# A change to a kernel

A Trainium2 kernel in Tile for eight cores. Each change is traced through the code before it is run; then its result is given, and at the end why.

## The inputs

From the reference program:

~~~python
kernel_name = 'mk_vit_tower_d1_tok_img512_r4_b5b8f3'
~~~

The reference program's inputs, by name, type and shape, before any split over the cores:

~~~text
x: bfloat16 [64, 112, 112, 3]
L0_tok_conv_w: bfloat16 [16, 16, 15, 128]
L0_tok_conv_b: bfloat16 [128]
L0_tok_gamma: bfloat16 [128]
L0_tok_beta: bfloat16 [128]
L0_tok_dense_w: bfloat16 [128, 128]
L0_tok_dense_b: bfloat16 [128]
L0_attn_gamma: bfloat16 [128]
L0_attn_w_qkv: bfloat16 [128, 1536]
L0_attn_w_out: bfloat16 [512, 128]
L0_ffn_Wg: bfloat16 [128, 8]
L0_ffn_W1: bfloat16 [8, 128, 512]
L0_ffn_b1: bfloat16 [8, 512]
L0_ffn_W2: bfloat16 [8, 512, 128]
L0_ffn_b2: bfloat16 [8, 128]
~~~

## The kernel

This version passes the check below. Lines that stand in the diff are not repeated here, as marked.

~~~python
import numpy as np
import ml_dtypes
import concourse.tile as tile
from concourse import mybir
ACT = mybir.ActivationFunctionType
ALU = mybir.AluOpType
AX = mybir.AxisListType
BF = mybir.dt.bfloat16
F32 = mybir.dt.float32
NIMG, GRID, D = 8, 7, 128
NT = GRID * GRID
TOK = NIMG * NT
NP = 4
PT = 2 * NT
W = 336
def input_shard_spec():
    return {"x": (("core_a", "core_b", "hbm"), None, None, None)}
def _bf(a):
    return np.asarray(a, dtype=np.float32).astype(ml_dtypes.bfloat16)
def _consts():
    def k(a, b):
        return a * 16 + b
    shift = np.zeros((128, 7, 128), np.float32)
    for a in range(8):
        for b in range(16):
            m = k(a, b)
            shift[m, 0, m] = 1
            if b + 1 < 16:
                shift[k(a, b + 1), 1, m] = 1
            if b - 1 >= 0:
                shift[k(a, b - 1), 2, m] = 1
            if a + 1 < 8:
                shift[k(a + 1, b), 3, m] = 1
            if a - 1 >= 0:
                shift[k(a - 1, b), 4, m] = 1
    for b in range(16):
        shift[k(0, b), 5, k(7, b)] = 1
        shift[k(7, b), 6, k(0, b)] = 1
    bord = np.zeros((128, 4, 32), np.float32)
    for b in range(16):
        bord[k(0, b), 0, b] = 1
        bord[k(7, b), 1, b] = 1
    for a in range(8):
# ... lines 44 to 61 stand in the diff
            for r in range(32):
                q = r if H == 0 else 24 + r
                ok = (q % 7 != 0) if g == 0 else (q % 7 != 6)
                mask[64 * H + 32 * g + r, 0] = 1.0 if ok else 0.0
    onehot = np.zeros((64, 8, 64), np.float32)
    for h in range(8):
        onehot[h, h, :] = 1.0
    oh = np.zeros((128, 512), np.float32)
    oh[0:64] = onehot.reshape(64, 512)
    oh[64:128] = onehot.reshape(64, 512)
# ... lines 72 to 77 stand in the diff
    wide_d = nc.inline_tensor(wide_np, name="c_wide")
    cs_d = nc.inline_tensor(cs_np, name="c_cs")
    mask_d = nc.inline_tensor(mask_np, name="c_mask")
    out = outs[0]
    with (
        tc.sbuf_pool(name="const", bufs=1) as cp,
# ... lines 84 to 170 stand in the diff
                mm = [(bm[0], chan(0, 3)) if g == 0 else (bm[1], chan(1, 4)),
                      (bm[2], chan(g, 1)), (bm[3], chan(g, 2))]
                for i, (l, r) in enumerate(mm):
# ... lines 174 to 380 stand in the diff
            dd = wp.tile([PT, 1], F32, name="dd")
            nc.vector.tensor_tensor(dd[:], m8[:, 1:2], m8[:, 0:1], op=ALU.subtract)
            th = wp.tile([PT, 1], F32, name="th")
            nc.scalar.activation(th[:], dd[:], ACT.Tanh, scale=0.5)
# ... lines 385 to 419 stand in the diff
~~~

## The check

Each version is built for the chip and then run in the instruction-level simulator with its race detector on. The run must end, and the outputs must be finite and agree with the reference within bounds. A version can fail by a data race, a semaphore race, a deadlock, NaN or inf, wrong values, a read of memory that it has not written, or a refusal by the build. The simulator fills memory that was never written with NaN and refuses most reads of bytes that still belong to an earlier tile. Tile gives a tile its slot at its first write; tiles of one tag take their slots in the order in which the code first writes them, while other ready work may be reordered; a deadlock over slots is found when the kernel is built.

## Change 1, to the kernel above

~~~diff
--- before.py
+++ after.py
@@ -44,18 +44,18 @@
         bord[k(a, 0), 2, 16 + a] = 1
         bord[k(a, 15), 3, 24 + a] = 1
     cen = np.eye(128) - 1.0 / 128
-    wide = np.concatenate([shift.reshape(128, -1), bord.reshape(128, -1), cen], axis=1)
+    drop = np.eye(128)
+    drop[127, :] = -1.0
+    drop[127, 127] = 0.0
+    wide = np.concatenate([shift.reshape(128, -1), bord.reshape(128, -1), cen, drop], axis=1)
     pos = np.arange(NT, dtype=np.float64)
     inv = 1.0 / 10000.0 ** (np.arange(0, 64, 2, dtype=np.float64) / 64)
     fr = np.repeat(pos[:, None] * inv[None, :], 2, axis=-1)
     cos, sin = np.cos(fr).T, np.sin(fr).T
-    cs = np.zeros((128, 2, 2, PT), np.float32)
+    cs = np.zeros((128, 2, 4, NT), np.float32)
     for h in range(2):
-        for i in range(2):
-            cs[64 * h:64 * h + 64, 0, 0, NT * i:NT * i + NT] = cos * 0.125
-            cs[64 * h:64 * h + 64, 0, 1, NT * i:NT * i + NT] = sin * 0.125
-            cs[64 * h:64 * h + 64, 1, 0, NT * i:NT * i + NT] = cos
-            cs[64 * h:64 * h + 64, 1, 1, NT * i:NT * i + NT] = sin
+        cs[64 * h:64 * h + 64, 0] = cos[:, None, :]
+        cs[64 * h:64 * h + 64, 1] = sin[:, None, :]
     mask = np.zeros((128, 1), np.float32)
     for H in range(2):
         for g in range(2):
@@ -72,6 +72,7 @@
     return _bf(wide), _bf(np.concatenate([cs.reshape(128, -1), oh], axis=1)), mask
 def kernel(tc: tile.TileContext, ins: dict, outs: list) -> None:
     nc = tc.nc
+    HT = 2 * PT
     pre = "L0_"
     x, conv_w = ins["x"], ins[pre + "tok_conv_w"]
     wide_np, cs_np, mask_np = _consts()
@@ -84,87 +85,143 @@
         tc.sbuf_pool(name="work", bufs=2) as wp,
         tc.psum_pool(name="ps", bufs=1) as pp,
     ):
-        wide = cp.tile([128, 7 * 128 + 128 + 128], BF, name="wide")
+        def mmt(shape, name, dt=F32):
+            return pp.tile(shape, dt, name=name, tag="mm", bufs=3)
+        def big(shape, name, dt=F32):
+            return pp.tile(shape, dt, name=name, tag="u", bufs=2)
+        warm = cp.tile([128, 512], BF, name="warm")
+        nc.vector.memset(warm[:], 0.0)
+        X = cp.tile([128, 10, W], BF, name="X")
+        nc.vector.memset(X[0:32, 0, :], 0.0)
+        nc.vector.memset(X[96:128, 0, :], 0.0)
+        xq = x[:, :, :, :].rearrange("i h w c -> (i h) (w c)").rearrange("(q r) c -> q r c", r=16)
+        wide = cp.tile([128, 10 * 128], BF, name="wide")
         nc.sync.dma_start(out=wide[:], in_=wide_d[:, :])
+        for H in range(2):
+            q0 = 24 * H
+            nc.scalar.dma_start(out=X[64 * H:64 * H + 32, 1:9, :], in_=xq[q0:q0 + 32, 0:8, :])
+            nc.sync.dma_start(out=X[64 * H + 32:64 * H + 64, 1:9, :], in_=xq[q0:q0 + 32, 8:16, :])
+        nc.gpsimd.dma_start(out=X[1:32, 0, :], in_=xq[0:31, 15, :])
+        nc.gpsimd.dma_start(out=X[64:96, 0, :], in_=xq[23:55, 15, :])
+        nc.gpsimd.dma_start(out=X[32:64, 0, :], in_=xq[1:33, 0, :])
+        nc.gpsimd.dma_start(out=X[96:127, 0, :], in_=xq[25:56, 0, :])
+        mask = cp.tile([128, 1], F32, name="mask")
+        nc.gpsimd.dma_start(out=mask[:], in_=mask_d[:, :])
         wn = cp.tile([128, 2, 1920], BF, name="wn")
         cw = conv_w[:, :, :, :].rearrange("(h a) b c d -> (a b) h (c d)", h=2)
-        X = cp.tile([128, 10, W], BF, name="X")
-        xr = x[:, :, :, :].rearrange("i h w c -> (i h) (w c)")
-        def xrows(q0, nq, r0, nr):
-            a = xr[16 * q0 + r0:16 * q0 + r0 + nr, :]
-            return bass_rows(xr, q0, nq, r0, nr)
-        def bass_rows(ap, q0, nq, r0, nr):
-            base = 16 * q0 + r0
-            full = ap.rearrange("(q r) c -> q r c", r=16)
-            s = r0
-            if 0 <= s and s + nr <= 16:
-                return full[q0:q0 + nq, s:s + nr, :]
-            raise ValueError
-        nc.sync.dma_start(out=wn[:, 0, :], in_=cw[:, 0, :])
-        nc.scalar.dma_start(out=wn[:, 1, :], in_=cw[:, 1, :])
-        nc.vector.memset(X[0:32, 0, :], 0.0)
-        nc.vector.memset(X[96:128, 0, :], 0.0)
-        for H in range(2):
-            q0 = 24 * H
-            nc.sync.dma_start(out=X[64 * H:64 * H + 32, 1:9, :], in_=bass_rows(xr, q0, 32, 0, 8))
-            nc.scalar.dma_start(out=X[64 * H + 32:64 * H + 64, 1:9, :], in_=bass_rows(xr, q0, 32, 8, 8))
-        nc.gpsimd.dma_start(out=X[1:32, 0, :], in_=bass_rows(xr, 0, 31, 15, 1)[:, 0, :])
-        nc.gpsimd.dma_start(out=X[64:96, 0, :], in_=bass_rows(xr, 23, 32, 15, 1)[:, 0, :])
-        nc.gpsimd.dma_start(out=X[32:64, 0, :], in_=bass_rows(xr, 1, 32, 0, 1)[:, 0, :])
-        nc.gpsimd.dma_start(out=X[96:127, 0, :], in_=bass_rows(xr, 25, 31, 0, 1)[:, 0, :])
-        mask = cp.tile([128, 1], F32, name="mask")
-        nc.gpsimd.dma_start(out=mask[:], in_=mask_d[:, :])
-        csoh = cp.tile([128, 2 * 2 * PT + 512], BF, name="csoh")
-        nc.sync.dma_start(out=csoh[:], in_=cs_d[:, :])
-        CS = csoh[:, 0:4 * PT].rearrange("p (k r t) -> p k r t", k=2, r=2)
-        OH = csoh[:, 4 * PT:].rearrange("p (h m) -> p h m", h=8)
-        def col(name, src, dt=BF, n=128):
+        for s in range(5):
+            eng = nc.scalar if s % 2 == 0 else nc.sync
+            eng.dma_start(out=wn[:, :, 384 * s:384 * s + 384], in_=cw[:, :, 384 * s:384 * s + 384])
+        def col(name, src, dt=BF):
             t = cp.tile([128, 1], dt, name=name)
             nc.gpsimd.dma_start(out=t[:], in_=src)
             return t
         cb_c = col("cb_c", ins[pre + "tok_conv_b"][:].unsqueeze(1))
         ga_c = col("ga_c", ins[pre + "tok_gamma"][:].unsqueeze(1))
         be_c = col("be_c", ins[pre + "tok_beta"][:].unsqueeze(1))
-        gq_c = col("gq_c", ins[pre + "attn_gamma"][:].unsqueeze(1))
         dw = cp.tile([128, 128], BF, name="dw")
         nc.sync.dma_start(out=dw[:], in_=ins[pre + "tok_dense_w"][:, :])
+        wq = cp.tile([128, 1536], BF, name="wq")
+        nc.scalar.dma_start(out=wq[:], in_=ins[pre + "attn_w_qkv"][:, :])
+        csoh = cp.tile([128, 2 * HT + 512], BF, name="csoh")
+        nc.sync.dma_start(out=csoh[:], in_=cs_d[:, :])
+        OH = csoh[:, 2 * HT:].rearrange("p (h m) -> p h m", h=8)
         db = cp.tile([1, 128], BF, name="db")
         nc.gpsimd.dma_start(out=db[:], in_=ins[pre + "tok_dense_b"][:].unsqueeze(0))
-        wq = cp.tile([128, 1536], BF, name="wq")
-        nc.sync.dma_start(out=wq[:], in_=ins[pre + "attn_w_qkv"][:, :])
+        gq_c = col("gq_c", ins[pre + "attn_gamma"][:].unsqueeze(1))
+        w1n = cp.tile([128, 8, 512], BF, name="w1n")
+        w1 = cp.tile([128, 8, 512], BF, name="w1")
+        w1s = ins[pre + "ffn_W1"][:, :, :].rearrange("e d f -> d e f")
+        nc.sync.dma_start(out=w1n[:, 0:4], in_=w1s[:, 0:4])
         wo = cp.tile([128, 4, 128], BF, name="wo")
-        nc.scalar.dma_start(out=wo[:], in_=ins[pre + "attn_w_out"][:, :].rearrange("(m p) d -> p m d", p=128))
+        nc.sync.dma_start(out=wo[:], in_=ins[pre + "attn_w_out"][:, :].rearrange("(m p) d -> p m d", p=128))
+        nc.sync.dma_start(out=w1n[:, 4:8], in_=w1s[:, 4:8])
         wg = cp.tile([128, 8], BF, name="wg")
         nc.gpsimd.dma_start(out=wg[:], in_=ins[pre + "ffn_Wg"][:, :])
         b2 = cp.tile([8, 128], BF, name="b2")
         nc.gpsimd.dma_start(out=b2[:], in_=ins[pre + "ffn_b2"][:, :])
-        w1n = cp.tile([128, 8, 512], BF, name="w1n")
-        nc.sync.dma_start(out=w1n[:], in_=ins[pre + "ffn_W1"][:, :, :].rearrange("e d f -> d e f"))
-        w1l = cp.tile([128, 8, 512], BF, name="w1l")
-        nc.sync.dma_start(out=w1l[0:127], in_=ins[pre + "ffn_W1"][:, 127, :].partition_broadcast(127))
-        w2 = cp.tile([128, 32, 128], BF, name="w2")
-        nc.sync.dma_start(
-            out=w2[:], in_=ins[pre + "ffn_W2"][:, :, :].rearrange("e (k p) d -> p (e k) d", p=128))
+        nc.gpsimd.dma_start(
+            out=w1[127:128].rearrange("p e f -> p (e f)"),
+            in_=ins[pre + "ffn_b1"][:, :].rearrange("e f -> (e f)").unsqueeze(0))
+        w2 = cp.tile([128, 8, 2, 256], BF, name="w2")
+        w2s = ins[pre + "ffn_W2"][:, :, :].rearrange("e (h p k) d -> p e h (k d)", h=2, k=2)
+        nc.sync.dma_start(out=w2[:, 0:4], in_=w2s[:, 0:4])
+        nc.sync.dma_start(out=w2[:, 4:8], in_=w2s[:, 4:8])
         ident = wide[:, 0:128]
         sh = [wide[:, 128 * i:128 * i + 128] for i in range(7)]
         bm = [wide[:, 896 + 32 * i:896 + 32 * i + 32] for i in range(4)]
         cen = wide[:, 1024:1152]
+        drop = wide[:, 1152:1280]
+        XB = cp.tile([128, 7, 3, 32], BF, name="XB")
+        nc.gpsimd.memset(XB[:], 0.0)
+        ones = cp.tile([128, 128], BF, name="ones")
+        nc.gpsimd.memset(ones[:], 1.0)
+        twos = cp.tile([8, 128], BF, name="twos")
+        nc.gpsimd.memset(twos[:], 2.0)
+        mhalf = cp.tile([128, 2], F32, name="mhalf")
+        nc.gpsimd.memset(mhalf[:], -0.5)
+        xnT, qk, mT, wi, va = [], [], [], [], []
+        for H in range(2):
+            t = cp.tile([128, 212], BF, name=f"xnT{H}")
+            nc.gpsimd.memset(t[:, HT:], 0.0)
+            xnT.append(t)
+            t = cp.tile([128, 8, 212], BF, name=f"qk{H}")
+            nc.gpsimd.memset(t[:, :, HT:], 0.0)
+            qk.append(t)
+        for p in range(NP):
+            t = cp.tile([128, 128], BF, name=f"mT{p}")
+            nc.gpsimd.memset(t[:], 0.0)
+            mT.append(t)
+            t = cp.tile([PT, 2, 128], BF, name=f"wi{p}")
+            nc.gpsimd.memset(t[:, :, 127:128], 1.0)
+            wi.append(t)
+            t = cp.tile([128, 8, 65], BF, name=f"v{p}")
+            nc.gpsimd.memset(t[:, :, 64:65], 1.0)
+            va.append(t)
+        ps = big([128, 512], "ps_warm")
+        for i in range(9):
+            nc.tensor.matmul(ps[:], lhsT=warm[:, 0:128], rhs=warm[:], start=True, stop=True)
+        XJ = cp.tile([128, 7, 8, 48], BF, name="XJ")
+        xm = X[:, 1:9, :].rearrange("p a (j e) -> p j a e", j=7)
+        nc.vector.tensor_copy(XJ[:, 0:4], xm[:, 0:4])
+        nc.vector.tensor_copy(XJ[:, 4:7], xm[:, 4:7])
+        nc.vector.tensor_scalar(
+            XB[:, :, :, 0:16], X[:, 0, :].rearrange("p (j b c) -> p j c b", j=7, b=16),
+            mask[:, 0:1], None, op0=ALU.mult)
+        xj = XJ[:].rearrange("p j a (b c) -> p a j b c", c=3)
+        for c in range(3):
+            nc.gpsimd.tensor_copy(XB[:, 1:7, c, 16:24], xj[:, :, 0:6, 15, c].rearrange("p a j -> p j a"))
+            nc.gpsimd.tensor_copy(XB[:, 0:6, c, 24:32], xj[:, :, 1:7, 0, c].rearrange("p a j -> p j a"))
+        XT = cp.tile([128, 4, 7, 128], BF, name="XT")
+        for kt in range(4):
+            rows = 128 if kt < 3 else 96
+            tp = big([128, 7, 128], "ps_xt", BF)
+            for j in range(7):
+                src = (XJ[:, j].rearrange("p a (b c) -> p (a b) c", c=3)[:, :, kt] if kt < 3
+                       else XB[:, j].rearrange("p c b -> p (c b)"))
+                nc.tensor.transpose(tp[0:rows, j, :], src, ident)
+            if kt % 2 == 0:
+                nc.vector.tensor_copy(XT[0:rows, kt], tp[0:rows])
+            else:
+                nc.scalar.copy(XT[0:rows, kt], tp[0:rows])
         def chan(h, s):
             return wn[:, h, 384 * s:384 * s + 384]
         we = cp.tile([128, 2, 3, 128], BF, name="we")
-        for h in range(2):
-            ps = pp.tile([128, 384], F32, name="ps_we", tag="mm", bufs=3)
-            mm = [(sh[0], chan(h, 0)), (sh[1], chan(h, 1)), (sh[2], chan(h, 2)),
-                  (sh[3], chan(h, 3)), (sh[4], chan(h, 4)),
-                  (sh[5], chan(1, 3)) if h == 0 else (sh[6], chan(0, 4))]
-            for i, (l, r) in enumerate(mm):
-                nc.tensor.matmul(ps[:], lhsT=l, rhs=r, start=(i == 0), stop=(i == 5))
-            if h == 0:
-                nc.scalar.copy(we[:, h].rearrange("p c d -> p (c d)"), ps[:])
-            else:
-                nc.vector.tensor_copy(we[:, h].rearrange("p c d -> p (c d)"), ps[:])
+        psw = [mmt([128, 384], f"ps_we{h}") for h in range(2)]
+        for s in range(5):
+            for h in range(2):
+                mm = [(sh[s], chan(h, s))]
+                if h == 0 and s == 3:
+                    mm.append((sh[5], chan(1, 3)))
+                if h == 1 and s == 4:
+                    mm.append((sh[6], chan(0, 4)))
+                for i, (l, r) in enumerate(mm):
+                    nc.tensor.matmul(psw[h][:], lhsT=l, rhs=r, start=(s == 0 and i == 0),
+                                     stop=(s == 4 and i == len(mm) - 1))
+        nc.scalar.copy(we[:, 0].rearrange("p c d -> p (c d)"), psw[0][:])
+        nc.vector.tensor_copy(we[:, 1].rearrange("p c d -> p (c d)"), psw[1][:])
         wb = cp.tile([96, 2, 128], BF, name="wb")
-        ps = pp.tile([128, 2, 128], F32, name="ps_wb", tag="mm", bufs=3)
+        ps = mmt([128, 2, 128], "ps_wb")
         for g in range(2):
             for c in range(3):
                 o = ps[32 * c:32 * c + 32, g, :]
@@ -174,207 +231,185 @@
                     nc.tensor.matmul(o, lhsT=l, rhs=r[:, 128 * c:128 * c + 128],
                                      start=(i == 0), stop=(i == 2), tile_position=(0, 32 * c))
         nc.vector.tensor_copy(wb[:], ps[0:96])
-        XB = cp.tile([128, 7, 3, 32], BF, name="XB")
-        nc.gpsimd.memset(XB[:], 0.0)
-        nc.vector.tensor_scalar(
-            XB[:, :, :, 0:16], X[:, 0, :].rearrange("p (j b c) -> p j c b", j=7, b=16),
-            mask[:, 0:1], None, op0=ALU.mult)
-        XJ = cp.tile([128, 7, 8, 48], BF, name="XJ")
-        xm = X[:, 1:9, :].rearrange("p a (j e) -> p j a e", j=7)
-        nc.vector.tensor_copy(XJ[:, 0:4], xm[:, 0:4])
-        nc.scalar.copy(XJ[:, 4:7], xm[:, 4:7])
-        xj = XJ[:].rearrange("p j a (b c) -> p a j b c", c=3)
-        for c in range(3):
-            nc.gpsimd.tensor_copy(XB[:, 1:7, c, 16:24], xj[:, :, 0:6, 15, c].rearrange("p a j -> p j a"))
-            nc.gpsimd.tensor_copy(XB[:, 0:6, c, 24:32], xj[:, :, 1:7, 0, c].rearrange("p a j -> p j a"))
-        XT = cp.tile([128, 8, TOK], BF, name="XT")
-        for kt in range(4):
-            rows = 128 if kt < 3 else 96
-            tp = pp.tile([128, 7, 128], BF, name="ps_xt", tag="tp", bufs=2)
-            for j in range(7):
-                src = XJ[:, j].rearrange("p a (b c) -> p (a b) c", c=3)[:, :, kt] if kt < 3 else XB[:, j].rearrange("p c b -> p (c b)")
-                nc.tensor.transpose(tp[0:rows, j, :], src, ident)
-            for H in range(2):
-                v = tp[0:rows, :, 64 * H:64 * H + 64].rearrange("p j (g q) -> p g j q", g=2)
-                v = v[:, :, :, 4 * H:4 * H + 28]
-                for g in range(2):
-                    ki = g * 3 + kt if kt < 3 else 6 + g
-                    o = XT[0:rows, ki, 196 * H:196 * H + 196].rearrange("p (q j) -> p j q", j=7)
-                    if (kt + g) % 2 == 0:
-                        nc.vector.tensor_copy(o, v[:, g])
-                    else:
-                        nc.scalar.copy(o, v[:, g])
+        yT = cp.tile([128, TOK], BF, name="yT")
+        ysq = cp.tile([128, TOK], BF, name="ysq")
+        for H in range(2):
+            ps = mmt([128, 196], "ps_y")
+            for n, kt in enumerate((0, 1, 2, 4, 5, 6, 3, 7)):
+                g, c = kt // 4, kt % 4
+                a = 68 * H + 32 * g
+                if c < 3:
+                    l, r = we[:, g, c, :], XT[:, c, :, a:a + 28]
+                else:
+                    l, r = wb[:, g, :], XT[0:96, 3, :, a:a + 28]
+                nc.tensor.matmul(ps[:], lhsT=l, rhs=r.rearrange("p j q -> p q j"), start=(n == 0), stop=(n == 7))
+            sl = slice(196 * H, 196 * H + 196)
+            nc.vector.tensor_scalar(yT[:, sl], ps[:], cb_c[:, 0:1], None, op0=ALU.add)
+            nc.scalar.activation(ysq[:, sl], ps[:], ACT.Square, bias=cb_c[:, 0:1])
         gd = cp.tile([128, 128], BF, name="gd")
         nc.gpsimd.tensor_scalar(gd[:], dw[:], ga_c[:, 0:1], None, op0=ALU.mult)
         gc = cp.tile([128, 129], BF, name="gc")
-        ps = pp.tile([128, 128], F32, name="ps_gc", tag="mm", bufs=3)
+        ps = mmt([128, 128], "ps_gc")
         nc.tensor.matmul(ps[:], lhsT=cen, rhs=gd[:], start=True, stop=True)
         nc.vector.tensor_copy(gc[:, 0:128], ps[:])
         nc.vector.memset(gc[:, 128:129], 1.0 / 128)
-        ones = cp.tile([128, 128], BF, name="ones")
-        nc.gpsimd.memset(ones[:], 1.0)
         beb = cp.tile([128, 128], BF, name="beb")
         nc.gpsimd.tensor_scalar(beb[:], ones[:], be_c[:, 0:1], None, op0=ALU.mult)
-        ps = pp.tile([128, 128], F32, name="ps_bias", tag="mm", bufs=3)
+        ps = mmt([128, 128], "ps_bias")
         nc.tensor.matmul(ps[:], lhsT=beb[:], rhs=dw[:], start=True, stop=False)
         nc.tensor.matmul(ps[:], lhsT=ones[0:1, :], rhs=db[:], start=False, stop=True)
         biasB = cp.tile([128, 128], F32, name="biasB")
         nc.vector.tensor_copy(biasB[:], ps[:])
-        twos = cp.tile([8, 128], BF, name="twos")
-        nc.gpsimd.memset(twos[:], 2.0)
-        ps = pp.tile([128, 128], F32, name="ps_b2", tag="mm", bufs=3)
+        wr = cp.tile([128, 512, 2], BF, name="wr")
+        wv2 = wq[:, 0:1024].rearrange("p (i two) -> p i two", two=2)
+        nc.vector.tensor_scalar(wr[:, :, 0], wv2[:, :, 1], -1.0, None, op0=ALU.mult)
+        nc.vector.tensor_copy(wr[:, :, 1], wv2[:, :, 0])
+        wrf = wr[:].rearrange("p i two -> p (i two)")
+        ps = mmt([128, 128], "ps_b2")
         nc.tensor.matmul(ps[:], lhsT=twos[:], rhs=b2[:], start=True, stop=True)
         b2B = cp.tile([128, 128], F32, name="b2B")
         nc.vector.tensor_copy(b2B[:], ps[:])
-        wp_q = cp.tile([128, 1536], BF, name="wp_q")
-        nc.vector.tensor_scalar(wp_q[:], wq[:], gq_c[:, 0:1], None, op0=ALU.mult)
-        wr = cp.tile([128, 512, 2], BF, name="wr")
-        wv2 = wp_q[:, 0:1024].rearrange("p (i two) -> p i two", two=2)
-        nc.gpsimd.tensor_scalar(wr[:, :, 0], wv2[:, :, 1], -1.0, None, op0=ALU.mult)
-        nc.gpsimd.tensor_copy(wr[:, :, 1], wv2[:, :, 0])
-        wrf = wr[:].rearrange("p i two -> p (i two)")
-        w1 = cp.tile([128, 8, 512], BF, name="w1")
-        for e in range(8):
-            nc.gpsimd.tensor_tensor(w1[0:127, e], w1n[0:127, e], w1l[0:127, e], op=ALU.subtract)
-        nc.gpsimd.dma_start(
-            out=w1[127:128].rearrange("p e f -> p (e f)"),
-            in_=ins[pre + "ffn_b1"][:, :].rearrange("e f -> (e f)").unsqueeze(0))
-        w1f = w1[:].rearrange("p e f -> p (e f)")
-        mhalf = cp.tile([128, 1], F32, name="mhalf")
-        nc.gpsimd.memset(mhalf[:], -0.5)
         res = cp.tile([PT, NP, 128], BF, name="res")
-        yT = cp.tile([128, TOK], BF, name="yT")
-        ysq = cp.tile([128, TOK], BF, name="ysq")
-        for H in range(2):
-            ps = pp.tile([128, 196], F32, name="ps_y", tag="mm", bufs=3)
-            for kt in range(8):
-                if kt < 6:
-                    l = we[:, kt // 3, kt % 3, :]
-                    r = XT[:, kt, 196 * H:196 * H + 196]
-                else:
-                    l, r = wb[:, kt - 6, :], XT[0:96, kt, 196 * H:196 * H + 196]
-                nc.tensor.matmul(ps[:], lhsT=l, rhs=r, start=(kt == 0), stop=(kt == 7))
-            sl = slice(196 * H, 196 * H + 196)
-            nc.vector.tensor_scalar(yT[:, sl], ps[:], cb_c[:, 0:1], None, op0=ALU.add)
-            nc.gpsimd.tensor_tensor(ysq[:, sl], yT[:, sl], yT[:, sl], op=ALU.mult)
-        def ln_scale(v_ap, eps, floor, tag):
-            t = wp.tile([PT, 1], F32, name="lnv_" + tag)
-            s = wp.tile([PT, 1], F32, name="lns_" + tag)
-            if floor:
-                nc.vector.tensor_scalar(t[:], v_ap, eps, 1e-16 / 128, op0=ALU.add, op1=ALU.mult)
-                nc.vector.tensor_tensor(t[:], t[:], v_ap, op=ALU.max)
-            else:
-                nc.vector.tensor_scalar(t[:], v_ap, eps, None, op0=ALU.add)
-            nc.gpsimd.tensor_tensor(s[:], t[:], mhalf[0:PT, :], op=ALU.pow)
+        def rsq(t, tag):
+            n = t.shape[1]
+            s = wp.tile([PT, n], F32, name="lns_" + tag)
+            nc.gpsimd.tensor_tensor(s[:], t[:], mhalf[0:PT, 0:n], op=ALU.pow)
             return s
-        def ln_stats(h, tag):
-            st = wp.tile([PT, 6], F32, name="bst_" + tag)
-            mv = wp.tile([PT, 2], F32, name="bmv_" + tag)
-            nc.vector.bn_stats(st[:], h[:])
-            nc.vector.bn_aggr(mv[:], st[:])
-            return mv
-        for p in range(NP):
-            ts = slice(PT * p, PT * p + PT)
-            ps = pp.tile([128, 132], F32, name="ps_h0", tag="mm", bufs=3)
-            nc.tensor.matmul(ps[0:PT, 0:129], lhsT=yT[:, ts], rhs=gc[:], start=True, stop=True)
-            nc.tensor.matmul(ps[0:PT, 129:130], lhsT=ysq[:, ts], rhs=gc[:, 128:129], start=True, stop=True)
-            st = wp.tile([PT, 2], F32, name="st1")
-            nc.vector.tensor_copy(st[:], ps[0:PT, 128:130])
-            va = wp.tile([PT, 1], F32, name="va1")
-            nc.vector.tensor_tensor(va[:], st[:, 0:1], st[:, 0:1], op=ALU.mult)
-            nc.vector.tensor_tensor(va[:], st[:, 1:2], va[:], op=ALU.subtract)
-            s1 = ln_scale(va[:], 1e-3, False, "a")
-            h0 = wp.tile([PT, 128], F32, name="h0")
-            nc.vector.scalar_tensor_tensor(h0[:], ps[0:PT, 0:128], s1[:, 0:1], biasB[0:PT, :],
-                                           op0=ALU.mult, op1=ALU.add)
-            mv = ln_stats(h0, "b")
-            s2 = ln_scale(mv[:, 1:2], 1e-5, True, "b")
-            xn = wp.tile([PT, 128], BF, name="xn")
-            nc.vector.tensor_scalar(xn[:], h0[:], mv[:, 0:1], s2[:, 0:1], op0=ALU.subtract, op1=ALU.mult)
-            tp = pp.tile([128, PT], BF, name="ps_xn", tag="tp", bufs=2)
-            nc.tensor.transpose(tp[:], xn[:], ident[0:PT, 0:PT])
-            xnT = wp.tile([128, 128], BF, name="xnT")
-            nc.gpsimd.memset(xnT[:, PT:], 0.0)
-            nc.vector.tensor_copy(xnT[:, 0:PT], tp[:])
-            qk = wp.tile([128, 8, 128], BF, name="qk")
-            nc.gpsimd.memset(qk[:, :, PT:], 0.0)
-            for b in range(4):
-                ps = pp.tile([128, 2, 2, PT], F32, name="ps_qk", tag="mm", bufs=3)
+        H0, H1, WT, EX = {}, {}, {}, {}
+        def norm(H):
+            ps = mmt([128, 2, 132], "ps_h0")
+            for j in range(2):
+                ts = slice(PT * (2 * H + j), PT * (2 * H + j) + PT)
+                nc.tensor.matmul(ps[0:PT, j, 0:129], lhsT=yT[:, ts], rhs=gc[:], start=True, stop=True)
+                nc.tensor.matmul(ps[0:PT, j, 129:130], lhsT=ysq[:, ts], rhs=gc[:, 128:129], start=True, stop=True)
+            st = wp.tile([PT, 2, 2], F32, name="st1")
+            nc.vector.tensor_copy(st[:], ps[0:PT, :, 128:130])
+            nv = wp.tile([PT, 2], F32, name="nv1")
+            nc.vector.tensor_tensor(nv[:], st[:, :, 0], st[:, :, 0], op=ALU.mult)
+            nc.vector.scalar_tensor_tensor(nv[:], st[:, :, 1], 1e-3, nv[:], op0=ALU.add, op1=ALU.subtract)
+            s1 = rsq(nv, "a")
+            h0 = wp.tile([PT, 2, 128], F32, name="h0")
+            mv = wp.tile([PT, 2, 2], F32, name="bmv_b")
+            for j in range(2):
+                nc.vector.scalar_tensor_tensor(h0[:, j], ps[0:PT, j, 0:128], s1[:, j:j + 1], biasB[0:PT, :],
+                                               op0=ALU.mult, op1=ALU.add)
+                H0[2 * H + j] = h0[:, j]
+            for j in range(2):
+                bs = wp.tile([PT, 6], F32, name="bst_b")
+                nc.vector.bn_stats(bs[:], h0[:, j])
+                nc.vector.bn_aggr(mv[:, j], bs[:])
+            t = wp.tile([PT, 2], F32, name="lnv_b")
+            nc.vector.tensor_scalar(t[:], mv[:, :, 1], 1e-5, 1e-16 / 128, op0=ALU.add, op1=ALU.mult)
+            nc.vector.tensor_tensor(t[:], t[:], mv[:, :, 1], op=ALU.max)
+            s2 = rsq(t, "b")
+            xn = wp.tile([PT, 2, 128], BF, name="xn")
+            tp = mmt([128, 2, PT], "ps_xn", BF)
+            for j in range(2):
+                nc.vector.tensor_scalar(xn[:, j], h0[:, j], mv[:, j, 0:1], s2[:, j:j + 1],
+                                        op0=ALU.subtract, op1=ALU.mult)
+                nc.tensor.transpose(tp[:, j], xn[:, j], ident[0:PT, 0:PT])
+            nc.vector.tensor_scalar(xnT[H][:, 0:HT], tp[:].rearrange("p j t -> p (j t)"), gq_c[:, 0:1], None,
+                                    op0=ALU.mult)
+        def project(H):
+            for b in (0, 2, 1, 3):
+                ps = big([128, 2, 512], "ps_qk")
                 for i in range(2):
                     m = 2 * b + i
-                    for r, wt in enumerate((wp_q, None)):
-                        l = wp_q[:, 128 * m:128 * m + 128] if r == 0 else wrf[:, 128 * m:128 * m + 128]
-                        nc.tensor.matmul(ps[:, i, r, :], lhsT=l, rhs=xnT[:, 0:PT], start=True, stop=True)
-                tm = wp.tile([128, 2, 2, PT], BF, name="tm", bufs=3)
-                cs = CS[:, b // 2].rearrange("p r t -> p (r t)").unsqueeze(1).to_broadcast([128, 2, 2 * PT])
-                nc.vector.tensor_tensor(tm[:].rearrange("p i r t -> p i (r t)"),
-                                        ps[:].rearrange("p i r t -> p i (r t)"), cs, op=ALU.mult)
-                nc.gpsimd.tensor_tensor(qk[:, 2 * b:2 * b + 2, 0:PT], tm[:, :, 0, :], tm[:, :, 1, :], op=ALU.add)
-            ps = pp.tile([128, 512], F32, name="ps_v", tag="mm", bufs=3)
-            for i in range(2):
-                nc.tensor.matmul(ps[64 * i:64 * i + 64, :], lhsT=xnT[:, NT * i:NT * i + 64],
-                                 rhs=wp_q[:, 1024:1536], start=True, stop=True, tile_position=(0, 64 * i))
-            v = wp.tile([128, 512], BF, name="v")
-            nc.scalar.copy(v[:], ps[:])
-            mx = wp.tile([128, 2, 4], BF, name="mx")
+                    for r in range(2):
+                        l = wq[:, 128 * m:128 * m + 128] if r == 0 else wrf[:, 128 * m:128 * m + 128]
+                        nc.tensor.matmul(ps[:, i, HT * r:HT * r + HT], lhsT=l, rhs=xnT[H][:, 0:HT],
+                                         start=True, stop=True)
+                tm = wp.tile([128, 2, 2, HT], BF, name="tm", bufs=4)
+                cs = csoh[:, 0:2 * HT].unsqueeze(1).to_broadcast([128, 2, 2 * HT])
+                src = ps[:, :, 0:2 * HT]
+                if (b, H) not in ((0, 0), (3, 0), (3, 1)):
+                    raw = wp.tile([128, 2, 2 * HT], BF, name="raw", bufs=3)
+                    nc.scalar.copy(raw[:], src)
+                    src = raw[:]
+                nc.vector.tensor_tensor(tm[:].rearrange("p i r t -> p i (r t)"), src, cs, op=ALU.mult)
+                eng = nc.vector if b == 3 else nc.gpsimd
+                eng.tensor_tensor(qk[H][:, 2 * b:2 * b + 2, 0:HT], tm[:, :, 0, :], tm[:, :, 1, :], op=ALU.add)
+            for j in range(2):
+                ps = mmt([128, 512], "ps_v")
+                for i in range(2):
+                    t0 = PT * j + NT * i
+                    nc.tensor.matmul(ps[64 * i:64 * i + 64, :], lhsT=xnT[H][:, t0:t0 + 64],
+                                     rhs=wq[:, 1024:1536], start=True, stop=True, tile_position=(0, 64 * i))
+                nc.scalar.copy(va[2 * H + j][:, :, 0:64], ps[:].rearrange("p (h d) -> p h d", h=8))
+        def scores(p):
+            H, t0 = p // 2, PT * (p % 2)
+            mx = wp.tile([128, 8], BF, name="mx")
             for r in range(2):
-                ps = pp.tile([128, 4, NT], F32, name="ps_s", tag="mm", bufs=3)
-                for i in range(2):
-                    for m in range(4):
-                        q = qk[64 * r:64 * r + 64, m, NT * i:NT * i + 64]
-                        k = qk[64 * r:64 * r + 64, 4 + m, NT * i:NT * i + NT]
+                ps = mmt([128, 4, NT], "ps_s")
+                for m in range(4):
+                    for i in range(2):
+                        a = t0 + NT * i
+                        q = qk[H][64 * r:64 * r + 64, m, a:a + 64]
+                        k = qk[H][64 * r:64 * r + 64, 4 + m, a:a + NT]
                         nc.tensor.matmul(ps[64 * i:64 * i + 64, m, :], lhsT=q, rhs=k, start=True, stop=True,
                                          tile_position=(64 * r, 64 * i))
-                nc.vector.tensor_reduce(mx[:, r, :], ps[:], axis=AX.X, op=ALU.max, negate=True)
-            tp = pp.tile([128, 128], BF, name="ps_mx", tag="tp", bufs=2)
-            nc.tensor.transpose(tp[0:8, :], mx[:].rearrange("p r m -> p (r m)"), ident)
-            mT = wp.tile([128, 128], BF, name="mT")
-            nc.gpsimd.memset(mT[:], 0.0)
-            nc.vector.tensor_copy(mT[0:8, :], tp[0:8, :])
-            nc.vector.tensor_copy(mT[64:72, :], tp[0:8, :])
-            ex = wp.tile([128, 2, 4, NT], BF, name="ex")
+                nc.vector.tensor_reduce(mx[:, 4 * r:4 * r + 4], ps[:], axis=AX.X, op=ALU.max, negate=True)
+            tp = mmt([128, 128], "ps_mx", BF)
+            nc.tensor.transpose(tp[0:8, :], mx[:], ident)
+            nc.vector.tensor_copy(mT[p][0:8, :], tp[0:8, :])
+            nc.vector.tensor_copy(mT[p][64:72, :], tp[0:8, :])
+            ex = wp.tile([128, 2, 4 * NT], BF, name="ex", bufs=4)
             for r in range(2):
-                ps = pp.tile([128, 4, NT], F32, name="ps_st", tag="mm", bufs=3)
-                for i in range(2):
-                    for m in range(4):
-                        q = qk[64 * r:64 * r + 64, m, NT * i:NT * i + NT]
-                        k = qk[64 * r:64 * r + 64, 4 + m, NT * i:NT * i + 64]
+                ps = mmt([128, 4, NT], "ps_st")
+                for m in range(4):
+                    for i in range(2):
+                        a = t0 + NT * i
+                        q = qk[H][64 * r:64 * r + 64, m, a:a + NT]
+                        k = qk[H][64 * r:64 * r + 64, 4 + m, a:a + 64]
                         o = ps[64 * i:64 * i + 64, m, :]
                         nc.tensor.matmul(o, lhsT=k, rhs=q, start=True, stop=False, tile_position=(64 * r, 64 * i))
                         nc.tensor.matmul(o, lhsT=OH[64 * r:64 * r + 64, 4 * r + m, :],
-                                         rhs=mT[64 * r:64 * r + 64, 64 * i:64 * i + NT],
+                                         rhs=mT[p][64 * r:64 * r + 64, 64 * i:64 * i + NT],
                                          start=False, stop=True, tile_position=(64 * r, 64 * i))
-                nc.scalar.activation(ex[:, r], ps[:], ACT.Exp)
-            oT = wp.tile([128, 4, PT], BF, name="oT")
-            for i in range(2):
-                ps = pp.tile([128, 2, 4, NT], F32, name="ps_o", tag="mm", bufs=3)
-                kp = slice(64 * i, 64 * i + NT)
-                for m in range(4):
-                    for r in range(2):
-                        e = ex[kp, r, m, :]
-                        h = 2 * m + r
-                        nc.tensor.matmul(ps[64 * r:64 * r + 64, 0, m, :], lhsT=v[kp, 64 * h:64 * h + 64], rhs=e,
-                                         start=True, stop=True, tile_position=(64 * i, 64 * r))
-                        nc.tensor.matmul(ps[64 * r:64 * r + 64, 1, m, :], lhsT=ones[kp, 0:64], rhs=e,
-                                         start=True, stop=True, tile_position=(64 * i, 64 * r))
-                rc = wp.tile([128, 4, NT], F32, name="rc")
-                nc.vector.reciprocal(rc[:], ps[:, 1])
-                nc.vector.tensor_tensor(oT[:, :, NT * i:NT * i + NT], ps[:, 0], rc[:], op=ALU.mult)
-            ps = pp.tile([128, 128], F32, name="ps_h1", tag="mm", bufs=3)
+                nc.scalar.activation(ex[:, r], ps[:].rearrange("p m t -> p (m t)"), ACT.Exp, scale=0.125)
+            EX[p] = ex
+        def attend(p):
+            h0, ex = H0[p], EX[p]
+            rc = wp.tile([128, 2, 4], F32, name="rc")
+            o = wp.tile([128, 8, 64], BF, name="o")
+            for f in range(2):
+                ps = mmt([128, 4, 65], "ps_o")
+                for hh in range(4):
+                    h = 4 * f + hh
+                    m, r = h // 2, h % 2
+                    for i in range(2):
+                        kp = slice(64 * i, 64 * i + NT)
+                        nc.tensor.matmul(ps[64 * i:64 * i + NT, hh, :], lhsT=ex[kp, r, NT * m:NT * m + NT],
+                                         rhs=va[p][kp, h, :], start=True, stop=True, tile_position=(64 * i, 64 * i))
+                nc.vector.reciprocal(rc[:, f], ps[:, :, 64])
+                nc.vector.tensor_tensor(o[:, 4 * f:4 * f + 4], ps[:, :, 0:64],
+                                        rc[:, f].unsqueeze(2).to_broadcast([128, 4, 64]), op=ALU.mult)
+            tp = mmt([128, 4, 128], "ps_oT", BF)
             for m in range(4):
-                nc.tensor.matmul(ps[0:PT, :], lhsT=oT[:, m, :], rhs=wo[:, m, :], start=(m == 0), stop=(m == 3))
+                nc.tensor.transpose(tp[:, m], o[:, 2 * m:2 * m + 2].rearrange("p h d -> p (h d)"), ident)
+            oT = wp.tile([128, 4, 2, NT], BF, name="oT")
+            nc.vector.tensor_copy(oT[:], tp[:].rearrange("p m (i q) -> p m i q", i=2)[:, :, :, 0:NT])
+            ps = mmt([128, 128], "ps_h1")
+            for m in range(4):
+                nc.tensor.matmul(ps[0:PT, :], lhsT=oT[:, m].rearrange("p i q -> p (i q)"), rhs=wo[:, m, :],
+                                 start=(m == 0), stop=(m == 3))
             h1 = wp.tile([PT, 128], F32, name="h1", bufs=4)
-            nc.vector.tensor_tensor(h1[:], ps[0:PT, :], h0[:], op=ALU.add)
-            mv = ln_stats(h1, "c")
-            s3 = ln_scale(mv[:, 1:2], 1e-5, False, "c")
+            nc.vector.tensor_tensor(h1[:], ps[0:PT, :], h0, op=ALU.add)
+            mv = wp.tile([PT, 2], F32, name="bmv_c")
+            bs = wp.tile([PT, 6], F32, name="bst_c")
+            nc.vector.bn_stats(bs[:], h1[:])
+            nc.vector.bn_aggr(mv[:], bs[:])
+            t = wp.tile([PT, 1], F32, name="lnv_c")
+            nc.vector.tensor_scalar(t[:], mv[:, 1:2], 1e-5, None, op0=ALU.add)
+            s3 = rsq(t, "c")
             x2 = wp.tile([PT, 128], BF, name="x2")
             nc.vector.tensor_scalar(x2[:], h1[:], mv[:, 0:1], s3[:, 0:1], op0=ALU.subtract, op1=ALU.mult)
             nc.gpsimd.tensor_tensor(h1[:], h1[:], b2B[0:PT, :], op=ALU.add)
-            tp = pp.tile([128, PT], BF, name="ps_x2", tag="tp", bufs=2)
+            tp = mmt([128, PT], "ps_x2", BF)
             nc.tensor.transpose(tp[:], x2[:], ident[0:PT, 0:PT])
             x2T = wp.tile([128, PT], BF, name="x2T")
             nc.vector.tensor_copy(x2T[:], tp[:])
-            ps = pp.tile([128, 8], F32, name="ps_lg", tag="mm", bufs=3)
+            ps = mmt([128, 8], "ps_lg")
             nc.tensor.matmul(ps[0:PT, :], lhsT=x2T[:], rhs=wg[:], start=True, stop=True)
             m8 = wp.tile([PT, 8], F32, name="m8")
             nc.vector.max(m8[:], ps[0:PT, :])
@@ -385,35 +420,82 @@
             pr = wp.tile([PT, 2], F32, name="pr")
             nc.vector.tensor_scalar(pr[:, 0:1], th[:], -0.5, 0.5, op0=ALU.mult, op1=ALU.add)
             nc.vector.tensor_scalar(pr[:, 1:2], th[:], 0.5, 0.5, op0=ALU.mult, op1=ALU.add)
-            wi = wp.tile([PT, 2, 128], BF, name="wi")
-            nc.gpsimd.memset(wi[:, :, 127:128], 1.0)
-            tp = pp.tile([128, 2, 128], BF, name="ps_wi", tag="tp", bufs=2)
+            tp = mmt([128, 2, 128], "ps_wi", BF)
             for i in range(2):
-                nc.vector.tensor_scalar(wi[:, i, 0:127], x2[:, 0:127], pr[:, i:i + 1], None, op0=ALU.mult)
-                nc.tensor.transpose(tp[:, i, 0:PT], wi[:, i, :], ident[0:PT, 0:PT])
-            wT = wp.tile([128, 2, PT], BF, name="wT")
+                nc.vector.tensor_scalar(wi[p][:, i, 0:127], x2[:, 0:127], pr[:, i:i + 1], None, op0=ALU.mult)
+                nc.tensor.transpose(tp[:, i, 0:PT], wi[p][:, i, :], ident[0:PT, 0:PT])
+            wT = wp.tile([128, 2, PT], BF, name="wT", bufs=4)
             nc.vector.tensor_copy(wT[:], tp[:, :, 0:PT])
+            H1[p] = h1
+            WT[p] = wT
+        def ffn(p):
+            last = p == NP - 1
             acc = pp.tile([128, 128], F32, name="ps_acc", tag="acc", bufs=1)
-            for f in range(16):
-                u = pp.tile([128, 2, 2, PT], F32, name="ps_u", tag="u", bufs=2)
-                for s in range(2):
-                    ft = 2 * f + s
-                    nc.tensor.matmul(u[:, s].rearrange("p i t -> p (i t)"), lhsT=w1f[:, 128 * ft:128 * ft + 128],
-                                     rhs=wT[:].rearrange("p i t -> p (i t)"), start=True, stop=True)
-                g = wp.tile([128, 2, 2, PT], BF, name="g", bufs=3)
-                nc.scalar.activation(g[:].rearrange("p s i t -> p (s i t)"),
-                                     u[:].rearrange("p s i t -> p (s i t)"), ACT.Gelu)
-                for s in range(2):
-                    ft = 2 * f + s
-                    for i in range(2):
-                        nc.tensor.matmul(acc[0:PT, :], lhsT=g[:, s, i, :], rhs=w2[:, ft, :],
-                                         start=(ft == 0 and i == 0), stop=(ft == 31 and i == 1))
-            nc.vector.tensor_tensor(res[:, p, :], acc[0:PT, :], h1[:], op=ALU.add)
-        every = cp.tile([PT, 8, NP * 128], BF, name="every")
-        with tc.collective(replica_groups=[list(range(8))], shared_outs=[every[:]], sems=1) as cc:
-            (recv,) = cc.sems
-            inc = cc.remote_dma_broadcast_einops(
-                every[:], res[:].rearrange("p c d -> p (c d)"), remote_sem=recv, repeat="R p f -> S p R f")
-            cc.wait_inc(recv, inc, acquire=[every[:]])
-        o = out[:, :, :].rearrange("b n d -> (b n) d").rearrange("(r c p) d -> p (r c) d", p=PT, c=NP)
-        nc.sync.dma_start(out=o, in_=every[:].rearrange("p r (c d) -> p (r c) d", c=NP))
+            rhs = WT[p][:].rearrange("p i t -> p (i t)")
+            for e in range(8):
+                u = big([128, 2, 512], "ps_u")
+                for s in range(4):
+                    hh, k = s // 2, s % 2
+                    nc.tensor.matmul(u[:, hh, 2 * PT * k:2 * PT * k + 2 * PT],
+                                     lhsT=w1[:, e, 256 * hh + k:256 * hh + 256:2], rhs=rhs, start=True, stop=True)
+                g = wp.tile([128, 2, 2, 2, PT], BF, name="g", bufs=4)
+                nc.scalar.activation(g[:].rearrange("p h k i t -> p h (k i t)"), u[:, :, 0:4 * PT], ACT.Gelu)
+                n = 2
+                if e % 8 in (1, 4, 6) or e % 8 in (0, 3):
+                    gs = wp.tile([128, 2, 2, 1, PT], BF, name="gs", bufs=4)
+                    eng = nc.gpsimd if e % 8 in (1, 4, 6) and not (last and e == 6) else nc.vector
+                    gv = g[:].rearrange("p h k i t -> p (h k) i t")
+                    eng.tensor_tensor(gs[:].rearrange("p h k i t -> p (h k i) t"), gv[:, :, 0], gv[:, :, 1],
+                                      op=ALU.add)
+                    g, n = gs, 1
+                for s in range(4):
+                    hh, k = s // 2, s % 2
+                    w = w2[:, e, hh, 128 * k:128 * k + 128]
+                    for i in range(n):
+                        first, stop = e == 0 and s == 0 and i == 0, e == 7 and s == 3 and i == n - 1
+                        if last:
+                            nc.tensor.matmul(acc[0:PT, :], lhsT=g[:, hh, k, i, :], rhs=w, start=first, stop=stop)
+                        else:
+                            nc.tensor.matmul(acc[:, 0:PT], lhsT=w, rhs=g[:, hh, k, i, :], start=first, stop=stop)
+            if last:
+                nc.vector.tensor_tensor(res[:, p, :], acc[0:PT, :], H1[p][:], op=ALU.add)
+            else:
+                aT = wp.tile([128, PT], BF, name="aT")
+                nc.vector.tensor_copy(aT[:], acc[:, 0:PT])
+                tp = mmt([128, 128], "ps_aT", BF)
+                nc.tensor.transpose(tp[0:PT, :], aT[:], ident)
+                nc.vector.tensor_tensor(res[:, p, :], tp[0:PT, :], H1[p][:], op=ALU.add)
+        def gather(p0, p1):
+            n = p1 - p0
+            every = cp.tile([PT, 8, n * 128], BF, name=f"every{p0}")
+            with tc.collective(replica_groups=[list(range(8))], shared_outs=[every[:]], sems=1) as cc:
+                (recv,) = cc.sems
+                inc = cc.remote_dma_broadcast_einops(
+                    every[:], res[:, p0:p1, :].rearrange("p c d -> p (c d)"), remote_sem=recv,
+                    repeat="R p f -> S p R f")
+                cc.wait_inc(recv, inc, acquire=[every[:]])
+            o = out[:, :, :].rearrange("b n d -> (b n) d").rearrange("(r c p) d -> p r c d", p=PT, c=NP)
+            for r in range(0, 8, 4):
+                eng = nc.sync if r == 0 else nc.scalar
+                for c in range(n):
+                    eng.dma_start(out=o[:, r:r + 4, p0 + c, :], in_=every[:, r:r + 4, 128 * c:128 * c + 128])
+        norm(0)
+        norm(1)
+        project(0)
+        scores(0)
+        scores(1)
+        project(1)
+        attend(0)
+        scores(2)
+        scores(3)
+        for e in range(8):
+            ps = mmt([128, 512], "ps_w1")
+            nc.tensor.matmul(ps[:], lhsT=drop, rhs=w1n[:, e], start=True, stop=True)
+            nc.scalar.copy(w1[0:127, e], ps[0:127])
+        for p in range(1, NP):
+            attend(p)
+        for p in range(NP):
+            ffn(p)
+            if p == 2:
+                gather(0, 3)
+        gather(3, 4)
~~~

### Trace

1. The hunks, in order.
 - `_consts`: `drop` is added to `wide` (10*128 columns), and `cs` becomes [128,2,4,49] without the 0.125.
 - Head of the kernel: helpers `mmt` (tag "mm", 3 slots) and `big` (tag "u", 2 slots); loads reordered; `w1l` gone; `w2` in a new layout; pads of `xnT`, `qk`, `mT`, `wi` and `va` set once.
 - Convolution: `XT` shrinks to four blocks, `psw` is accumulated s-major, and `ysq` moves to ScalarE.
 - Per-pair body: split into `norm`, `project`, `scores`, `attend`, `ffn` and `gather`; `ps_o` is transposed in meaning, with token rows and 65 columns.
 - Tail: two gathers and a fixed call order.

2. PSUM space. Tag "mm" has as its largest tile [128,512] F32 = 2048 bytes, one bank, so 3 banks. Tag "u" has [128,2,512] F32 = 4096 bytes, two banks, so 4 banks. `acc` takes 1. The sum is 8, which is exactly the file, and the old "tp" tag is gone. No matmul output crosses a bank: in `ps_qk`, `HT * r + HT` ends at 392 of 512; in `ps_u`, `2 * PT * k + 2 * PT` ends at 392. It fits.

3. Constants. `wide` is 896 + 128 + 128 + 128 = 1280 columns, matching `10 * 128`. `cs.reshape(128, -1)` is 392 and `oh` 512, giving 904 = `2 * HT + 512`. The lost 0.125 comes back as `scale=0.125` in the Exp, and the max is taken of the same unscaled scores. `drop` as lhsT gives row m = w1n[m] - w1n[127] for m < 127, the old subtraction; row 127 of `w1` comes from the DMA, and `w1[0:127, e]` leaves it alone. Agrees.

4. Convolution slices. With `a = 68 * H + 32 * g`, the starts are 0, 32, 68 and 100, each plus 28; the last ends at 128. The old form was 64H + 32g + 4H, the same. The `kt` list pairs 3 and 7 with `wb` and the others with `we[:, g, c]`. Rows 96..127 of `XT[:, 3]` are never written and `XT[0:96, 3]` never reads them. In `psw`, h=0 starts only at s=0 and stops at s=4; h=1 has two matmuls at s=4 and stops on the second. The two groups sit in separate slots, thus separate banks, so one group's start does not clear the other's bits.

5. Does any read of `qk` or `xnT` pass the written width? Largest start is 98 + 49 = 147, plus 64 = 211, below 212; columns 196..211 are zeroed by the memsets, and 0..195 are written by `project` and `norm`. Closed by `memset(t[:, :, HT:], 0.0)`.

6. FFN layout. `w2s` uses f = 256h + 2p + k; `w1[:, e, 256 * hh + k:256 * hh + 256:2]` has 128 columns with the same f. `gs` sums over i, after which n = 1. For pairs 0..2 the accumulator is [d, token], copied to `aT` and transposed back into `tp[0:PT, :]`. Only `acc[:, 0:PT]` is read there. Consistent.

7. Tiles kept across functions: `h0` has 2 slots, each for two pairs, and `norm` runs twice; `ex`, `wT` and `h1` have 4 for four pairs. No tile is displaced before its use, so no slot cycle shows. `acc` with one slot is read by VectorE before the next pair's first write, a plain wait.

8. PSUM tiles read over all 128 partitions: which writes cover them? `ps_v`: `ps[64 * i:64 * i + 64, :]` for i = 0, 1 covers 0..127. `ps_s`: lhsT is `a:a + 64`, output `64 * i:64 * i + 64`, all covered. `ps_st`: lhsT is k of 64 columns, all covered. `ps_mx` is read at rows 0..7, all written by the transpose. These close.

9. The same question for `ps_o`. The write is `nc.tensor.matmul(ps[64 * i:64 * i + NT, hh, :], lhsT=ex[kp, r, NT * m:NT * m + NT], rhs=va[p][kp, h, :], ...)`. First trip, f=0, hh=0, i=0: lhsT has 49 columns, so partitions 0..48, columns 0..64. For i=1: partitions 64..112. Last trip, f=1, hh=3: the same partitions. Partitions 49..63 and 113..127 are written by no matmul, and nothing memsets the tile.
 The reads are `nc.vector.reciprocal(rc[:, f], ps[:, :, 64])` and `ps[:, :, 0:64]`, both over all 128 partitions. So 15 + 15 partitions are read under a tile that never wrote them. The old code wrote `64 * r:64 * r + 64` by head rows, with full coverage.

10. Does something else fill those rows? The Trainium skill, on PSUM, says that for inactive partitions of a written quadrant the bit is set and the data are left untouched, so the matmul does not write them. The three "mm" slots were used before by tiles such as `ps_st` and `ps_w1`, so the rows hold an earlier tile's bytes, which the simulator refuses to have read. The order of reuse does not matter: whatever the slot, the rows are not this tile's.

11. Does the later code make it harmless? `oT` takes `[:, :, :, 0:NT]`, dropping those token rows, so the values would not matter, but the reciprocal is executed before that and reads them.

12. Remaining places. `ps_h0` is read at `0:PT`, columns 0..129, all written. `ps_w1` is read at 0..126. `gather(0, 3)` reads `res[:, 0:3]`, written by pairs 0..2, and pair 3 writes a different slice. `every0` and `every3` are separate tiles with separate collectives. ScalarE and VectorE both read `ps_y`; bank tracking orders them. No earlier fault shows.

13. Weighing: the layouts, the slots and the pads hold, but in `attend(0)` the reciprocal reads `ps_o` rows 49..63 and 113..127, which no instruction of that tile wrote. This happens on every schedule, before any output is formed. The forecast is a refused read of another tile's or unwritten bytes.

Verdict before the run: it reads memory that it has not written, or goes out of bounds (chance of passing: 6 in 100).

### Result

The version read memory that it had not written, or went out of bounds.

~~~text
concourse.bass_interp.WorkerFailure: Worker process crashed during simulation: 1 (exit code 1), 2 (exit code 1), 3 (exit code 1), 4 (exit code 1), 5 (exit code 1), 6 (exit code 1), 7 (exit code 1), 8 (exit code 1)
Worker 1 raised RuntimeError: Attempt to read data for psum tensor ps_o_621 (id: 40) accessed memory that's potentially conflicting with
- ps_h0_337 (line 89, id: 14)
- ps_st_555 (line 89, id: 33)
~~~

## Trying a fix

Step 9 found it: ps_o_621 is read over 128 partitions with rows 49..63 and 113..127 unwritten, so bytes of ps_h0_337 and ps_st_555 remain. Widening lhsT to 64 columns covers them and also fills o for its transposes; ex then needs 147 + 64 = 211 written columns.

~~~diff
--- before.py
+++ after.py
@@ -354,5 +354,6 @@
             nc.vector.tensor_copy(mT[p][0:8, :], tp[0:8, :])
             nc.vector.tensor_copy(mT[p][64:72, :], tp[0:8, :])
-            ex = wp.tile([128, 2, 4 * NT], BF, name="ex", bufs=4)
+            ex = wp.tile([128, 2, 212], BF, name="ex", bufs=4)
+            nc.gpsimd.memset(ex[:, :, 4 * NT:], 1.0)
             for r in range(2):
                 ps = mmt([128, 4, NT], "ps_st")
@@ -367,5 +368,5 @@
                                          rhs=mT[p][64 * r:64 * r + 64, 64 * i:64 * i + NT],
                                          start=False, stop=True, tile_position=(64 * r, 64 * i))
-                nc.scalar.activation(ex[:, r], ps[:].rearrange("p m t -> p (m t)"), ACT.Exp, scale=0.125)
+                nc.scalar.activation(ex[:, r, 0:4 * NT], ps[:].rearrange("p m t -> p (m t)"), ACT.Exp, scale=0.125)
             EX[p] = ex
         def attend(p):
@@ -380,5 +381,5 @@
                     for i in range(2):
                         kp = slice(64 * i, 64 * i + NT)
-                        nc.tensor.matmul(ps[64 * i:64 * i + NT, hh, :], lhsT=ex[kp, r, NT * m:NT * m + NT],
+                        nc.tensor.matmul(ps[64 * i:64 * i + 64, hh, :], lhsT=ex[kp, r, NT * m:NT * m + 64],
                                          rhs=va[p][kp, h, :], start=True, stop=True, tile_position=(64 * i, 64 * i))
                 nc.vector.reciprocal(rc[:, f], ps[:, :, 64])
~~~

Both matmuls now cover partitions 0..127. Extra query columns hold the next head's positive exponentials or the pad of ones, so their sums have finite reciprocals, and `oT` drops those rows. `ex` grows by 64 bytes per partition in each of four slots, which is small. The residual risk is a later fault in the feed-forward part or the two gathers, neither of which the failed run may have reached. Chance of passing: 82 in 100.

The patched version passed the check.

The run confirms that the widened `ps_o` and the padded `ex` pass the whole check, both gathers included; the patched version was not run on a chip. The patch cures the fault and keeps the new layout, at the price of 15 surplus query columns per matmul. In the forecast, "the next head's positive exponentials" is loose: the extra columns are those of m + 1 at the same r, so of head h + 2.

## Why change 1 failed

The rule comes from the simulator: most reads of bytes that still belong to an earlier tile are refused, VectorE's read of `ps_o` among them, used later or not. The earlier kernel wrote `ps[64 * r:64 * r + 64, ...]`, covering each row that VectorE read.

Harm on a chip is unclear: the stale rows would enter the PE transpose of `o`, which the Trainium skill's TensorE page writes as `out = in.T @ identity`. Whether a stale inf or NaN would spread was not tried.

The trace in hindsight. The forecast was right. Step 9 decided it, setting rows 0..48 and 64..112 against two reads over 128 partitions.

Step 10 is false for the first `ps_o` where it names `ps_w1` as an earlier user: that loop stands after `attend(0)`, and tiles of one tag are first written in code order. Counted so, the first `ps_o` is the 27th of tag "mm". With the three slots in rotation (likely), the 24th, a `ps_st`, covers columns 0..195, and the 9th, a `ps_h0`, reaches past 259, the last column read.

Step 11's "so the values would not matter" is a guess, since the rows pass the transpose first. The failed run settles only that the read is refused although the rows are later dropped.

To carry over. When a matmul's `lhsT` is narrowed or its output axes are swapped, compare the output partitions written with those every later read covers, even where a later slice drops the extra rows.
